# A change to a kernel

A Trainium2 kernel in raw Bass. Each change is traced through the code before it is run; then its result is given, and at the end why.

## The inputs

From the reference program:

~~~python
kernel_name = 'mk_hybrid_d1_jaxref_r4_7a97df'
~~~

The reference program's inputs, by name, type and shape:

~~~text
L0_attn_a_x: float32 [8, 512, 256]
L0_attn_a_c_attn_w: float32 [768, 256]
L0_attn_a_c_attn_b: float32 [768]
L0_attn_a_q2l_w: float32 [32, 16]
L0_attn_a_q2l_b: float32 [32]
L0_attn_a_kv2l_w: float32 [32, 16]
L0_attn_a_kv2l_b: float32 [32]
L0_attn_a_l2o_w: float32 [16, 32]
L0_attn_a_l2o_b: float32 [16]
L0_attn_a_wqk_w: float32 [32, 32]
L0_attn_a_wqk_b: float32 [32]
L0_attn_a_cproj_w: float32 [256, 256]
L0_attn_a_cproj_b: float32 [256]
L0_attn_b_gamma: float32 [256]
L0_attn_b_beta: float32 [256]
L0_attn_b_in_w: float32 [256, 1024]
L0_attn_b_conv_w: float32 [512, 4]
L0_attn_b_conv_b: float32 [512]
L0_attn_b_xproj_w: float32 [512, 96]
L0_attn_b_dt_w: float32 [64, 512]
L0_attn_b_dt_b: float32 [512]
L0_attn_b_A_log: float32 [512, 16]
L0_attn_b_D_skip: float32 [512]
L0_attn_b_conv_w_b: float32 [512, 4]
L0_attn_b_conv_b_b: float32 [512]
L0_attn_b_xproj_w_b: float32 [512, 96]
L0_attn_b_dt_w_b: float32 [64, 512]
L0_attn_b_dt_b_b: float32 [512]
L0_attn_b_A_log_b: float32 [512, 16]
L0_attn_b_D_skip_b: float32 [512]
L0_attn_b_merge_w: float32 [1024, 512]
L0_attn_b_out_w: float32 [512, 256]
L0_ffn_w_gate: float32 [704, 256]
L0_ffn_w_up: float32 [704, 256]
L0_ffn_w_down: float32 [256, 704]
~~~

## The kernel

This version passes the check below. Parts that the changes do not touch are left out, as marked.

~~~python
from contextlib import ExitStack
from itertools import chain
import numpy as np
import concourse.bass as bass
from concourse import mybir
from concourse.alu_op_type import AluOpType as ALU
ACT = mybir.ActivationFunctionType
AX = mybir.AxisListType
F32 = mybir.dt.float32
BF16 = mybir.dt.bfloat16
I32 = mybir.dt.int32
P = 128
B, T, C = 8, 512, 256
TT = T // P
CK = C // P
H, HD, L = 16, 16, 32
HL = H * L
MT = HL // P
F = 704
FT = (F + P - 1) // P
FR = F - (FT - 1) * P
FH = F // 2
BLK = 16
DI, DS, DC, DR = 512, 16, 4, 64
DT = DI // P
PAD = DC - 1
TP = T + 2 * PAD
XD = DR + 2 * DS
EPS = 1e-5
NP, NQ = 2 * DT, DS // 2
NU = NP * NQ
NK = B * NU
NG = B * NP
SLOTS, BS, CS = 4, 2, 3
ADDED, SHARED = range(21, 43), ()
YB = 2
SB = (3, 4, 5, 6, 7)
SCALE = float(L) ** -0.5
NEG = -1e30
MAGIC = 1.5 * 2.0 ** 22
EXPONENT = 0x7F800000
LEAST, MOST = -1e-22, 1e25
TIE = 1.0 + 2.0 ** -22
EXP_SET = "natural_log_exp_and_others"
class Steps:
    def __init__(self, sem, known):
        self.sem, self.known = sem, known
        self.n = 0
        self.names = {}
    def mark(self, *name):
        self.n += 1
        if name:
            self.names[name] = self.n
        return 1
    def at(self, *name):
        return self.known.get(name, 1)
    def table(self):
        return self.names
HEADS = [(r, m) for a in range(2) for m in range(MT) for r in (2 * a, 2 * a + 1)]
def attention_steps():
    order, at, ready_t, ready_p = [], {}, {}, {}
    def place():
        for t in sorted(ready_t):
            if len(order) >= ready_t[t]:
                ready_p[t] = len(order) + 4
                del ready_t[t]
                order.append(("T", t, 0, 0))
                return True
        for t in sorted(ready_p):
            if len(order) >= ready_p[t]:
                del ready_p[t]
                order.append(("P", t, 0, 0))
                return True
        return False
    for t in range(TT):
        n = T // ((t + 1) * P)
        for o in range(0, H, n):
            while o % 2 == 0 and place():
                pass
            at[t, o + n - 1] = len(order)
            order.append(("S", t, o, n))
        ready_t[t] = len(order) + 7
    while ready_t or ready_p:
        if not place():
            order.append(("N", 0, 0, 0))
    return order, at
STEPS, HEAD_AT = attention_steps()
NS = len(STEPS)
LAST = [HEAD_AT[t, H - 1] for t in range(TT)]
RING = {i: n for n, i in enumerate(i for i in range(NS) if STEPS[i][0] == "S")}
BY_RING = {n: i for i, n in RING.items()}
def before(i, kinds, stride):
    i -= stride
    while i >= 0 and STEPS[i][0] not in kinds:
        i -= stride
    return i
def earlier(i, n):
    return BY_RING.get(RING[i] - n, -1)
def mixed_with(i):
    kind, t, o, n = STEPS[i]
    return i if n > 1 or o % 2 else i + 1
MERGE_N, FFN_N, LAT_N, ATT_N, PREP_N = 18, 53, 26, NS + 3, 32
PREP_EARLY = 25
VISITS = {
    "merge": (1, 5, 4, 0, 1, 0, 1, 0, 1, 5),
    "ffn2": (2, 4, 0, 6, 0, 11, 2, 6, 3, 4, 3, 4, 3, 5),
    "lat": (1, 2, 2, 2, 1, 0, 3, 2, 4, 2, 0, 2, 0, 5, 0),
    "att": (0, 2, 2, 1, 1, 1, 2, 1, 0, 3, 1, 0, 2, 1, 4, 4, 1, 0, 0, 2, 1, 1,
            0, 3, 0, 2, 0, 4, 1, 1, 2, 1, 3, 1, 0, 4, 1, 2, 3, 0, 1, 3, 0, 0, 3),
    "ffn1": (5, 2, 7, 9, 2, 5, 3, 4, 2, 6, 5, 3),
    "early": (2, 3, 4, 0, 1, 1, 0, 0, 6, 0, 2, 6),
    "late": (1, 0, 0, 0, 0, 0, 0, 1, 1, 0, 4, 0, 0, 0, 0),
}
def pace(b):
    stages = ["merge"]
    if b >= 1:
        stages += ["ffn2"]
    if b + 1 < B:
        stages += ["lat", "att", "ffn1", "early", "late"]
    out = [n for s in stages for n in VISITS[s]]
    assert len(out) <= 2 * NU, len(out)
    return out + [0] * (2 * NU - len(out))
def advance(side, visits):
    for _ in range(visits):
        next(side)
def drain(side):
    for _ in side:
        pass
def hybrid_block(nc, known, d, out):
    with ExitStack() as ctx:
        def sb(name, shape, dt=F32):
            return ctx.enter_context(nc.sbuf_tensor("sb_" + name, shape, dt))
        def sem(name):
            return ctx.enter_context(nc.semaphore(name))
        def scratch(name, shape):
            return nc.dram_tensor(name, shape, F32, kind="Internal").ap()
        ident = sb("ident", [P, P])
        identb = sb("identb", [P, P], BF16)
        maskb = sb("maskb", [P, P], BF16)
        cos, sin = sb("cos", [P, T]), sb("sin", [P, T])
        ones = sb("ones", [L + 1, P])
        zerob = sb("zerob", [P, P], BF16)
        e16 = sb("e16", [1, 17])
        w_lat = [[sb(f"w_lat{w}{r}", [P, CK, HL]) for r in range(2)] for w in range(2)]
        b_lat = sb("b_lat", [P, 2 * 2 * MT])
        w_qk = sb("w_qk", [P, P])
        b_qk = sb("b_qk", [P, 1])
        w_v = sb("w_v", [P, CK, C])
        biases = sb("biases", [L + 1, C])
        b_v, b_proj = biases[0:1], biases[L:L + 1]
        w_proj = sb("w_proj", [P, MT, C])
        w_gu = sb("w_gu", [P, CK, 2 * F])
        w_down = sb("w_down", [P, FT, C])
        w_in = sb("w_in", [P, CK, 2 * DI])
        w_conv = sb("w_conv", [P, 2, DT, DC])
        b_conv = sb("b_conv", [P, 2, DT])
        w_x = sb("w_x", [P, 2, DT, XD])
        w_dt = sb("w_dt", [DR, 2, DI])
        b_dt = sb("b_dt", [P, 2, DT])
        neg_a = sb("neg_a", [P, 2, DT, DS])
        d_skip = sb("d_skip", [P, 2, DT])
        w_merge = sb("w_merge", [P, 2 * DT, DI])
        w_out = sb("w_out", [P, DT, C])
        gamma, beta = sb("gamma", [P, CK]), sb("beta", [P, CK])
        x, xin = sb("x", [P, TT, C]), sb("xin", [P, TT, C])
        stats = sb("stats", [P, 2, TT, 6])
        moment = sb("moment", [P, 2, 5, TT])
        mean, var, ve = sb("mean", [P, 2, TT]), sb("var", [P, 2, TT]), sb("ve", [P, 2, TT])
        rstd, rstd3, ve3 = sb("rstd", [P, 2, TT]), sb("rstd3", [P, TT]), sb("ve3", [P, TT])
        own_rows = sb("own_rows", [P, 4])
        minus_half, minus_one = sb("minus_half", [P, TT]), sb("minus_one", [P, 1])
        nmax, esum, einv = sb("nmax", [P, TT * H]), sb("esum", [P, TT * H]), sb("einv", [P, TT * H])
        NB, XB = F // BLK, 2 * C // BLK
        q_amax, q_s, q_r = sb("q_amax", [P, NB]), sb("q_s", [P, NB]), sb("q_r", [P, NB])
        qx_amax, qx_s, qx_r = sb("qx_amax", [P, 2, XB]), sb("qx_s", [P, 2, XB]), sb("qx_r", [P, 2, XB])
        ARENA = 29200
        arena = sb("arena", [P, ARENA])
        place = [0]
        def area(*shape, start=None, rows=P):
            if start is not None:
                place[0] = start
            n = int(np.prod(shape))
            a = place[0]
            place[0] += n
            assert place[0] <= ARENA, place[0]
            v = arena[0:rows, a:a + n]
            if len(shape) == 2:
                v = v.rearrange("p (a b) -> p a b", b=shape[1])
            if len(shape) == 3:
                v = v.rearrange("p (a b c) -> p a b c", b=shape[1], c=shape[2])
            return v
        ycat = area(2 * DT, T, start=0)
        soft = area(4, T)
        zt = soft[:, 3]
        dt, u, xcr = area(2, T), area(2, T), area(2, T)
        rows_b, rows_c = [area(2, T) for _ in range(BS)], [area(2, T) for _ in range(CS)]
        dBu = [area(2, T) for _ in range(SLOTS)]
        at_xT = place[0]
        xT, xh, xq = area(CK, T), area(TT, C), area(TT, C)
        W = place[0]
        lat = [area(MT, T, start=W), area(MT, T)]
        val = area(TT * C + HD)
        at_cs = place[0]
        cs, sn = area(2, T), area(2, T)
        pr, prT = area(2, T, start=at_cs), area(3, T)
        yT, einv_wide = area(T, start=at_xT), area(T)
        qz = area(MT, 4, P)
        qnx = [area(2 * C, start=W), area(2 * C)]
        sg, hh, qn, qm = area(F), area(F), area(F), area(F)
        qmx = sg[:, 0:2 * C]
        hq = area(2, F)
        hqT = area(2, FT, P)
        xs = area(DT, TP, start=W)
        xc = [area(DT, T), arena[:, at_xT + CK * T:W].rearrange("p (a b) -> p a b", b=T)]
        xds = [area(T, rows=XD), area(T, rows=XD)]
        zs = area(DT, T)
        zraw = zs
        yg = arena[:, W:W + DT * T].rearrange("p (a b) -> p a b", b=T)
        qn_w, qm_w = [area(F, start=0), area(F)], [area(F), area(F)]
        wat = area(3 * H, C, rows=HD)
        rows_gu = area(2 * F * CK)
        rows_d = area(CK * F)
        qk17, bq17 = area(2, 2 * L, rows=17), area(3 * H, rows=17)
        kv2l_a, l2oT, mt17 = area(17, rows=L), area(HD, rows=L), area(HD, rows=17)
        lob = area(HD, rows=1)
        a_log = area(2, DT * DS)
        psum = ctx.enter_context(nc.psum_tensor("banks", [P, 8, T], F32))
        rows_bc = scratch("rows_bc", (B, 2, 2 * DS, T))
        kept_x = scratch("kept_x", (B, P, TT, C))
        kept_zs = scratch("kept_zs", (B, P, DT, T))
        kept_xc = scratch("kept_xc", (B, 2, P, DT, T))
        kept_z = scratch("kept_z", (B, 2, P, DT, T))
        s_w, s_xin, s_out = sem("weights_loaded"), sem("x_loaded"), sem("out_stored")
        s_rows = [sem("b_c_rows_stored_0"), sem("b_c_rows_stored_1")]
        s_kept_x, s_kept_zs = sem("residual_stored"), sem("gate_stored")
        s_kept_xc = [sem("xc_stored_0"), sem("xc_stored_1")]
        s_kept_z = [sem("dt_input_stored_0"), sem("dt_input_stored_1")]
        s_x, s_yg = sem("residual_loaded"), sem("gate_loaded")
        s_zt = sem("dt_input_loaded")
        s_xcr = [sem("xc_loaded_0"), sem("xc_loaded_1")]
        s_b = [sem(f"b_spread_{i}") for i in range(BS)]
        s_c = [sem(f"c_spread_{i}") for i in range(CS)]
        V = Steps(sem("vector_steps"), known.get("V", {}))
        A = Steps(sem("scalar_steps"), known.get("A", {}))
        E = Steps(sem("tensor_steps"), known.get("E", {}))
        G = Steps(sem("gpsimd_steps"), known.get("G", {}))
        def col(ap, n):
            return ap.rearrange("(a p) -> p a", p=n)
        loads = [
            (ident[:, :], d["c_ident"]), (identb[:, :], d["c_identb"]), (maskb[:, :], d["c_mask"]),
            (cos[:, :], d["c_cos"]), (sin[:, :], d["c_sin"]),
            (ones[0:1, :], d["c_ones"]), (ones[L:L + 1, :], d["c_ones"]), (e16[:, :], d["c_e16"]),
            (wat, d["c_attn_w"].rearrange("(s j) c -> j s c", j=HD)),
            (bq17[0:HD], d["c_attn_b"].rearrange("(s j) -> j s", j=HD)),
            (bq17[HD:HD + 1], d["c_ones"][:, 0:3 * H]),
            (kv2l_a[:, 0:HD], d["kv2l_w"]), (kv2l_a[:, HD:HD + 1], d["kv2l_b"].rearrange("(a b) -> a b", b=1)),
            (l2oT, d["l2o_w"].rearrange("o l -> l o")),
            (lob, d["l2o_b"].rearrange("(a b) -> a b", a=1)),
            (b_proj, d["cproj_b"].rearrange("(a b) -> a b", a=1)),
            (w_in[:, :, :], d["in_w"].rearrange("(a p) n -> p a n", p=P)),
            (w_merge[:, :, :], d["merge_w"].rearrange("(a p) n -> p a n", p=P)),
            (w_out[:, :, :], d["out_w"].rearrange("(a p) n -> p a n", p=P)),
            (gamma[:, :], col(d["gamma"], P)), (beta[:, :], col(d["beta"], P)),
        ]
        for w, name in enumerate(("q2l", "kv2l")):
            loads += [(qk17[0:HD, w, 0:L], d[name + "_w"].rearrange("l j -> j l")),
                      (qk17[HD:HD + 1, w, 0:L], d[name + "_b"].rearrange("(a b) -> a b", b=1))]
        for r in range(4):
            loads += [(w_qk[L * r:L * r + L, L * r:L * r + L], d["wqk_w"].rearrange("m l -> l m")),
                      (b_qk[L * r:L * r + L, :], d["wqk_b"].rearrange("(a b) -> a b", b=1))]
            loads += [(w_proj[L * r:L * r + HD], d["cproj_t"].rearrange("(g j o) c -> j o g c", j=4, o=HD)[r])]
        rg = rows_gu.rearrange("p (a b) -> p a b", b=C)
        full = FT - 1
        loads += [
            (rg[:, 0:full], d["w_gate"][0:full * P].rearrange("(a p) c -> p a c", p=P)),
            (rg[0:FR, full], d["w_gate"][full * P:F]),
            (rg[FR:P, full], d["w_up"][0:P - FR]),
            (rg[:, FT:2 * full + 1], d["w_up"][P - FR:F].rearrange("(a p) c -> p a c", p=P)),
            (rows_d.rearrange("p (a b) -> p a b", b=F), d["w_down"].rearrange("(a p) f -> p a f", p=P)),
        ]
        for s, e in enumerate(("", "_b")):
            loads += [
                (w_conv[:, s], d["conv_w" + e].rearrange("(a p) k -> p a k", p=P)),
                (b_conv[:, s], col(d["conv_b" + e], P)),
                (w_x[:, s], d["xproj_w" + e].rearrange("(a p) n -> p a n", p=P)),
                (w_dt[:, s], d["dt_w" + e]),
                (b_dt[:, s], col(d["dt_b" + e], P)),
                (a_log[:, s].rearrange("p (a n) -> p a n", n=DS), d["A_log" + e].rearrange("(a p) n -> p a n", p=P)),
                (d_skip[:, s], col(d["D_skip" + e], P)),
            ]
        LOADED = 16 * len(loads)
        def by_block(ap):
            return ap.rearrange("p (a e) -> p a e", e=BLK)
        def by_scale(scales, n):
            return scales[:, 0:n // BLK].unsqueeze(2).to_broadcast([P, n // BLK, BLK])
        def weight_rows(i):
            return rows_gu[:, i * F:i * F + F] if i < 2 * CK else rows_d[:, (i - 2 * CK) * F:(i - 2 * CK) * F + F]
        def pair(tiles, which):
            return tiles[:, 2 * which:2 * which + 2].rearrange("p a b -> p (a b)")
        x_dram = d["x"].rearrange("b (t p) c -> b p t c", p=P)
        out_dram = out.rearrange("b (t p) c -> b p t c", p=P)
        def unit(K):
            b, k = divmod(K, NU)
            p, q = divmod(k, NQ)
            return b, p, q, p // DT, p % DT
        def added(K):
            return K % NU in ADDED
        def shared(K):
            return K % NU in SHARED
        def tile_at(t):
            return 9 + 8 * t
        def lat_banks(j):
            return (SB[0], SB[1]) if j in (0, 2, 4, 5, 6) else (SB[2], SB[3])
        LAT_AT = (4, 6, 8, 10, 12, 15, 18, 20)
        def prep_bank(m):
            return SB[(2 + m) % 4]
        def dt_bank(m):
            return (SB[0], SB[1], SB[3], SB[2])[m]
        block = ctx.enter_context(nc.Block())
        def idle(n):
            for _ in range(n):
                yield
        @block.sync
        def _(sp):
            sp.wait_ge(V.sem, V.at("cleared"))
            for dst, src in loads:
                sp.dma_start(dst, src, allow_slow_non_contiguous=True).then_inc(s_w, 16)
            def merge(c, n):
                latest = min((c + 2 if n is None else n) - 1, B - 1)
                for v in range(MERGE_N):
                    if v == 0:
                        if c == B - 1:
                            store_out(c - 1)
                            sp.wait_ge(s_out, 16 * c)
                        if latest >= 0:
                            done = 16 * (latest + 1)
                            sp.wait_ge(s_kept_x, done)
                            sp.wait_ge(s_kept_zs, done)
                            for s in range(2):
                                sp.wait_ge(s_kept_xc[s], done)
                                sp.wait_ge(s_kept_z[s], done)
                                sp.wait_ge(s_rows[s], done)
                        if n is not None:
                            if n >= 1:
                                sp.wait_ge(V.sem, V.at("attended", n - 1, TT - 1))
                            sp.dma_start(xin[:, :, :], x_dram[n]).then_inc(s_xin, 16)
                        if c is not None:
                            sp.dma_start(yg, kept_zs[c]).then_inc(s_yg, 16)
                            sp.dma_start(x[:, :, :], kept_x[c]).then_inc(s_x, 16)
                    yield
            def store_out(c):
                sp.wait_ge(V.sem, V.at("ffn_out", c, 1, TT - 1))
                sp.dma_start(out_dram[c], x[:, :, :]).then_inc(s_out, 16)
            def latents(n):
                for v in range(LAT_N):
                    if v == 3 and n >= 2:
                        store_out(n - 2)
                    yield
            def prep(n):
                for v in range(PREP_N):
                    if v == 6:
                        sp.wait_ge(G.sem, G.at("residual", n))
                        sp.dma_start(kept_x[n], x[:, :, :]).then_inc(s_kept_x, 16)
                    if v == 17:
                        sp.wait_ge(A.sem, A.at("z", n, DT - 1))
                        sp.dma_start(kept_zs[n], zs).then_inc(s_kept_zs, 16)
                    for s, first in ((0, 19), (1, 25)):
                        if v == first:
                            sp.wait_ge(A.sem, A.at("xc", n, s, DT - 1))
                            sp.dma_start(kept_xc[n, s], xc[s]).then_inc(s_kept_xc[s], 16)
                        if v == first + 2:
                            sp.wait_ge(A.sem, A.at("xds", n, s))
                            sp.dma_start(rows_bc[n, s], xds[s][DR:XD]).then_inc(s_rows[s], 16)
                        if v == first + 5:
                            sp.wait_ge(A.sem, A.at("zraw", n, s, DT - 1))
                            sp.dma_start(kept_z[n, s], zraw).then_inc(s_kept_z[s], 16)
                    yield
            def beside(c, n):
                yield from merge(c, n)
                if c is not None:
                    yield from idle(FFN_N)
                if n is not None:
                    yield from latents(n)
                    yield from idle(ATT_N + FFN_N)
                    yield from prep(n)
            def load_z(g):
                b, p = divmod(g, NP)
                s, m = divmod(p, DT)
                if g >= 1:
                    sp.wait_ge(G.sem, G.at("soft_sum", g - 1))
                sp.wait_ge(s_kept_z[s], 16 * (b + 1))
                sp.dma_start(zt, kept_z[b, s, :, m]).then_inc(s_zt, 16)
            def load_xc(g):
                b, p = divmod(g, NP)
                s, m = divmod(p, DT)
                if g >= 2:
                    sp.wait_ge(V.sem, V.at("ycat", g - 2))
                sp.wait_ge(s_kept_xc[s], 16 * (b + 1))
                sp.dma_start(xcr[:, g % 2], kept_xc[b, s, :, m]).then_inc(s_xcr[g % 2], 16)
            def spread_b(K):
                b, p, q, s, m = unit(K)
                if m == 0 and q == 0:
                    sp.wait_ge(s_rows[s], 16 * (b + 1))
                if K >= BS:
                    sp.wait_ge(G.sem, G.at("dBu", K - BS))
                rows = rows_bc[b, s, 2 * q:2 * q + 2]
                sp.dma_start(rows_b[K % BS], rows.unsqueeze(0).to_broadcast([P, 2, T])).then_inc(s_b[K % BS], 16)
            def spread_c(K):
                b, p, q, s, m = unit(K)
                if m == 0 and q == 0:
                    sp.wait_ge(s_rows[s], 16 * (b + 1))
                if K >= CS and shared(K - CS):
                    sp.wait_ge(G.sem, G.at("hc", K - CS))
                elif K >= CS:
                    sp.wait_ge(V.sem, V.at("hc", K - CS, 1))
                rows = rows_bc[b, s, DS + 2 * q:DS + 2 * q + 2]
                sp.dma_start(rows_c[K % CS], rows.unsqueeze(0).to_broadcast([P, 2, T])).then_inc(s_c[K % CS], 16)
            drain(beside(None, 0))
            load_z(0)
            load_xc(0)
            for K in range(BS):
                spread_b(K)
            for K in range(CS):
                spread_c(K)
            for K in range(BS, BS + 2):
                spread_b(K)
            load_z(1)
            for b in range(B):
                visits = pace(b)
                side = beside(b - 1 if b >= 1 else None, b + 1 if b + 1 < B else None)
                for k in range(NU):
                    K = b * NU + k
                    g, q = divmod(K, NQ)
                    advance(side, visits[2 * k])
                    if K + BS + 2 < NK:
                        spread_b(K + BS + 2)
                    if K + CS < NK:
                        spread_c(K + CS)
                    if q == 0 and g + 1 < NG:
                        load_xc(g + 1)
                    if q == NQ - 2 and g + 2 < NG:
                        load_z(g + 2)
                    advance(side, visits[2 * k + 1])
            drain(beside(B - 1, None))
            store_out(B - 1)
            sp.wait_ge(s_out, 16 * B)
        @block.vector
        def _(v):
            def after(n):
                v.wait_ge(V.sem, n)
            def amax(src, dst, *name):
                v.tensor_reduce(dst, by_block(src), AX.X, ALU.max, apply_absolute_value=True).then_inc(V.sem, V.mark())
            def scales(amax_, s):
                after(V.n)
                v.tensor_scalar(s, amax_, 1.0 / 6.0, 1e-12, ALU.mult, ALU.max).then_inc(V.sem, V.mark())
                after(V.n)
                v.tensor_scalar(amax_, s, TIE, None, ALU.mult).then_inc(V.sem, V.mark())
            def inverse(amax_, r):
                after(V.n)
                v.reciprocal(r, amax_).then_inc(V.sem, V.mark())
            def scaled(src, r, qn_, n):
                after(V.n)
                v.tensor_tensor(by_block(qn_), by_block(src), by_scale(r, n), ALU.mult).then_inc(V.sem, V.mark())
            def exponents(qn_, qm_):
                after(V.n)
                v.tensor_scalar(qm_.bitcast(I32), qn_.bitcast(I32), EXPONENT, None, ALU.bitwise_and
                                ).then_inc(V.sem, V.mark())
            def magic(qm_):
                after(V.n)
                v.tensor_scalar(qm_, qm_, 1.0, MAGIC, ALU.max, ALU.mult).then_inc(V.sem, V.mark())
            def add_magic(qn_, qm_):
                after(V.n)
                v.tensor_tensor(qn_, qn_, qm_, ALU.add).then_inc(V.sem, V.mark())
            def grid(qn_, qm_, *name):
                after(V.n)
                v.tensor_tensor(qn_, qn_, qm_, ALU.subtract).then_inc(V.sem, V.mark("grid", *name))
            def tile_stats(w, src, t):
                v.bn_stats(stats[:, w, t], src).then_inc(V.sem, V.mark())
            def moments(w):
                after(V.n)
                v.tensor_tensor(moment[:, w, 0], stats[:, w, :, 1], stats[:, w, :, 4], ALU.add).then_inc(V.sem, V.mark())
                v.tensor_tensor(moment[:, w, 1], stats[:, w, :, 1], stats[:, w, :, 4], ALU.subtract
                                ).then_inc(V.sem, V.mark())
                v.tensor_tensor(moment[:, w, 2], stats[:, w, :, 2], stats[:, w, :, 5], ALU.add).then_inc(V.sem, V.mark())
                after(V.n)
                v.tensor_scalar(mean[:, w], moment[:, w, 0], 0.5, None, ALU.mult).then_inc(V.sem, V.mark())
                v.scalar_tensor_tensor(moment[:, w, 3], moment[:, w, 1], 0.25, moment[:, w, 1], ALU.mult, ALU.mult
                                       ).then_inc(V.sem, V.mark())
            def variance(w, *name):
                after(V.n)
                v.scalar_tensor_tensor(var[:, w], moment[:, w, 2], 1.0 / C, moment[:, w, 3], ALU.mult, ALU.add
                                       ).then_inc(V.sem, V.mark())
                after(V.n)
                v.tensor_scalar(ve[:, w], var[:, w], EPS, None, ALU.add).then_inc(V.sem, V.mark("var", *name))
            def normalize(w, src, dst, t, *name):
                v.tensor_scalar(dst[:, t], src[:, t], mean[:, w, t:t + 1], rstd[:, w, t:t + 1], ALU.subtract, ALU.mult
                                ).then_inc(V.sem, V.mark(*name))
            def merge(c, n):
                for i in range(MERGE_N):
                    if n is not None:
                        if i == 1:
                            v.wait_ge(s_xin, 16 * (n + 1))
                        if i in (1, 2):
                            tile_stats(0, xin[:, 2 * i - 2], 2 * i - 2)
                            tile_stats(0, xin[:, 2 * i - 1], 2 * i - 1)
                        if i == 4:
                            moments(0)
                        if i == 5:
                            variance(0, n, "first")
                    if c is not None:
                        if i in (3, 6, 8, 11):
                            j = (3, 6, 8, 11).index(i)
                            v.wait_ge(E.sem, E.at("merged", c, j))
                            if j == 0:
                                v.wait_ge(s_yg, 16 * (c + 1))
                            v.tensor_tensor(yg[:, j], yg[:, j], psum[:, SB[j]], ALU.mult
                                            ).then_inc(V.sem, V.mark("yg", c, j))
                        if 13 <= i < 13 + TT:
                            t = i - 13
                            v.wait_ge(E.sem, E.at("mamba", c, t))
                            if t == 0:
                                v.wait_ge(s_x, 16 * (c + 1))
                            v.tensor_tensor(x[:, t], x[:, t], psum[:, SB[t], 0:C], ALU.add
                                            ).then_inc(V.sem, V.mark("mixed_in", c, t))
                        if 14 <= i < 14 + TT:
                            v.wait_ge(V.sem, V.at("mixed_in", c, i - 14))
                            tile_stats(1, x[:, i - 14], i - 14)
                    yield
            def ffn(b, f):
                for i in range(FFN_N):
                    if i == 0:
                        moments(1)
                        variance(1, b, "ffn", f)
                    if i in (2, 5):
                        w = i // 3
                        if w == 0:
                            v.wait_ge(G.sem, G.at("rstd", b, "ffn", f))
                        normalize(1, x, xh, 2 * w)
                        normalize(1, x, xh, 2 * w + 1)
                    for w, first in ((0, 2), (1, 6)):
                        if i == first:
                            after(V.n)
                            amax(pair(xh, w), qx_amax[:, w])
                            scales(qx_amax[:, w], qx_s[:, w])
                        if i == first + 1:
                            inverse(qx_amax[:, w], qx_r[:, w])
                            scaled(pair(xh, w), qx_r[:, w], qnx[w], 2 * C)
                            exponents(qnx[w], qmx)
                        if i == first + 2:
                            magic(qmx)
                            add_magic(qnx[w], qmx)
                        if i == first + 3:
                            grid(qnx[w], qmx, b, f, "x", w)
                    for t in range(TT):
                        d = i - tile_at(t)
                        if d == 5:
                            v.wait_ge(E.sem, E.at("up", b, f, t))
                            v.wait_ge(A.sem, A.at("silu", b, f, t))
                            v.tensor_tensor(hh.rearrange("p (a b) -> p a b", b=FH),
                                            sg.rearrange("p (a b) -> p a b", b=FH),
                                            psum[:, SB[2]:SB[3] + 1, 0:FH], ALU.mult).then_inc(V.sem, V.mark("h", b, f, t))
                        if d == 6:
                            if t >= 1:
                                v.wait_ge(G.sem, G.at("hq", b, f, t - 1))
                            v.wait_ge(V.sem, V.at("h", b, f, t))
                            amax(hh, q_amax[:, :])
                            scales(q_amax[:, :], q_s[:, :])
                        if d == 7:
                            inverse(q_amax[:, :], q_r[:, :])
                            scaled(hh, q_r, qn, F)
                        if d == 8:
                            exponents(qn, qm)
                            magic(qm)
                        if d == 9:
                            add_magic(qn, qm)
                        if d == 10:
                            grid(qn, qm, b, f, "h", t)
                        if d == 18:
                            v.wait_ge(E.sem, E.at("down", b, f, t))
                            v.tensor_tensor(x[:, t], x[:, t], psum[:, SB[4], 0:C], ALU.add
                                            ).then_inc(V.sem, V.mark("ffn_out", b, f, t))
                        if d == 19 and f == 0:
                            v.wait_ge(V.sem, V.at("ffn_out", b, f, t))
                            tile_stats(1, x[:, t], t)
                    yield
            def latents(n):
                for i in range(LAT_N):
                    if i == 0:
                        v.wait_ge(G.sem, G.at("rstd", n, "first"))
                        for t in range(TT):
                            normalize(0, xin, xh, t, "normed", n, t)
                    for j, first in enumerate(LAT_AT):
                        w, m = divmod(j, MT)
                        for r, (to, table) in enumerate(((cs, cos), (sn, sin))):
                            if i == first + 1 + r:
                                v.wait_ge(E.sem, E.at("lat_ps", n, j, r))
                                if j >= 2:
                                    v.wait_ge(G.sem, G.at("lat", n, j - 2))
                                at = (2 * w + r) * MT + m
                                v.scalar_tensor_tensor(to[:, j % 2], psum[:, lat_banks(j)[r]], b_lat[:, at:at + 1],
                                                       table[:, :], ALU.add, ALU.mult
                                                       ).then_inc(V.sem, V.mark("rope", n, j, r))
                    yield
            def attention(n):
                for i in range(ATT_N):
                    if 0 <= i - 1 < NS:
                        kind, t, o, ne = STEPS[i - 1]
                        bank = SB[(i - 1) % 3]
                        if kind == "S":
                            kl, at = (t + 1) * P, t * H + o
                            v.wait_ge(E.sem, E.at("score", n, i - 1))
                            v.tensor_reduce(nmax[:, at:at + ne],
                                            psum[:, bank, 0:ne * kl].rearrange("p (e k) -> p e k", k=kl),
# ... lines 614 to 668 left out
            def beside(c, n):
                yield from merge(c, n)
                if c is not None:
                    yield from ffn(c, 1)
                if n is not None:
                    yield from latents(n)
                    yield from attention(n)
                    yield from ffn(n, 0)
                    yield from prep(n)
            def make_ycat(g):
                b, p = divmod(g, NP)
                s, m = divmod(p, DT)
                v.wait_ge(E.sem, E.at("summed", g * NQ + NQ - 1))
                if p == 0 and b >= 1:
                    v.wait_ge(E.sem, E.at("merged", b - 1, DT - 1))
                v.scalar_tensor_tensor(ycat[:, p], xcr[:, g % 2], d_skip[:, s, m:m + 1], psum[:, YB],
                                       ALU.mult, ALU.add).then_inc(V.sem, V.mark("ycat", g))
# ... lines 686 to 717 left out
            for b in range(B):
                visits = pace(b)
                side = beside(b - 1 if b >= 1 else None, b + 1 if b + 1 < B else None)
                for k in range(NU):
                    K = b * NU + k
# ... lines 723 to 734 left out
                    for e in range(1 if shared(K) else 2):
                        if e == 0:
                            v.wait_ge(s_c[K % CS], 16 * (K // CS + 1))
                        v.wait_ge(V.sem, V.at("scan", K, e))
                        v.tensor_tensor(dBu[K % SLOTS][:, e], psum[:, e], rows_c[K % CS][:, e], ALU.mult
                                        ).then_inc(V.sem, V.mark("hc", K, e))
                    if q == 0 and g >= 1:
                        make_ycat(g - 1)
# ... lines 743 to 746 left out
        def _(g):
            def power(dst, src, *name):
                g.wait_ge(V.sem, V.at(*name[1:]))
                nc.gpsimd.tensor_tensor(dst, src, minus_half[:, :], ALU.pow).then_inc(G.sem, G.mark(*name[0]))
            def merge(c, n):
                for i in range(MERGE_N):
                    if i == 6 and n is not None:
                        power(rstd[:, 0], ve[:, 0], ("rstd", n, "first"), "var", n, "first")
                    yield
# ... lines 756 to 788 left out
            def spread_heads(n, t, a):
                nc.gpsimd.tensor_tensor(qz[:, :, 2 * a:2 * a + 2],
                                        lat[0][:, :, t * P:t * P + P].unsqueeze(2).to_broadcast([P, MT, 2, P]),
                                        own_rows[:, 2 * a:2 * a + 2].unsqueeze(1).unsqueeze(3).to_broadcast([P, MT, 2, P]),
                                        ALU.mult).then_inc(G.sem, G.mark("qz", n, t, a))
            def attention(n):
                for i in range(ATT_N):
                    for t in range(1, TT):
                        for a in range(2):
                            at = HEAD_AT[t - 1, 8 * a + 7]
                            if i == at + 1:
                                g.wait_ge(E.sem, E.at("score", n, at))
                                spread_heads(n, t, a)
                    yield
            def prep(n):
                for i in range(PREP_N):
                    if i == 1:
                        power(rstd[:, 1], ve[:, 1], ("rstd", n, "prep"), "var", n, "prep")
                    if i == 3:
                        power(rstd3[:, :], ve3[:, :], ("rstd3", n), "var3", n)
                    if i == 5:
                        nc.gpsimd.tensor_tensor(x[:, :, :], x[:, :, :], xh[:, :, :], ALU.add
                                                ).then_inc(G.sem, G.mark("residual", n))
                    yield
            def beside(c, n):
                yield from merge(c, n)
                if c is not None:
                    yield from ffn(c, 1)
                if n is not None:
                    yield from latents(n)
                    yield from attention(n)
                    yield from ffn(n, 0)
                    yield from prep(n)
            def soft_sums(p):
                g.wait_ge(A.sem, A.at("soft_back", p))
                nc.gpsimd.tensor_tensor(soft[:, 1], soft[:, 1], soft[:, 3], ALU.add).then_inc(G.sem, G.mark("soft_sum", p))
                nc.gpsimd.tensor_tensor(soft[:, 0], soft[:, 0], soft[:, 2], ALU.subtract
                                        ).then_inc(G.sem, G.mark("soft_rest", p))
            def make_dt(p):
                if p >= 2:
                    g.wait_ge(A.sem, A.at("dA", (p - 2) * NQ + NQ - 1, 1))
                g.wait_ge(G.sem, G.at("soft_rest", p))
                nc.gpsimd.tensor_tensor(dt[:, p % 2], soft[:, 0], soft[:, 1], ALU.add).then_inc(G.sem, G.mark("dt", p))
            def make_u(p):
                edge = 0 if p % NP < DT else T - 1
                g.wait_ge(G.sem, G.at("dt", p))
                g.wait_ge(s_xcr[p % 2], 16 * (p // 2 + 1))
                nc.gpsimd.tensor_tensor(u[:, p % 2], dt[:, p % 2], xcr[:, p % 2], ALU.mult).then_inc(G.sem, G.mark("u", p))
                g.wait_ge(G.sem, G.at("u", p))
                nc.gpsimd.memset(dt[:, p % 2, edge:edge + 1], MOST).then_inc(G.sem, G.mark("edge", p))
            def make_dBu(K):
                p = K // NQ
                g.wait_ge(s_b[K % BS], 16 * (K // BS + 1))
                if K >= SLOTS:
                    g.wait_ge(E.sem, E.at("summed", K - SLOTS))
                if K % NQ == 0:
                    g.wait_ge(G.sem, G.at("u", p))
                nc.gpsimd.tensor_tensor(dBu[K % SLOTS], u[:, p % 2].unsqueeze(1).to_broadcast([P, 2, T]), rows_b[K % BS],
                                        ALU.mult).then_inc(G.sem, G.mark("dBu", K))
            def weigh_state(K):
                g.wait_ge(V.sem, V.at("scan", K, 1))
                g.wait_ge(s_c[K % CS], 16 * (K // CS + 1))
                nc.gpsimd.tensor_tensor(dBu[K % SLOTS][:, 1], dBu[K % SLOTS][:, 1], rows_c[K % CS][:, 1], ALU.mult
                                        ).then_inc(G.sem, G.mark("hc", K))
            def add_states(K):
                g.wait_ge(V.sem, V.at("hc", K, 1))
                nc.gpsimd.tensor_tensor(dBu[K % SLOTS][:, 0], dBu[K % SLOTS][:, 0], dBu[K % SLOTS][:, 1], ALU.add
                                        ).then_inc(G.sem, G.mark("pair", K))
# ... lines 857 to 866 left out
            for b in range(B):
                visits = pace(b)
                side = beside(b - 1 if b >= 1 else None, b + 1 if b + 1 < B else None)
                for k in range(NU):
                    K = b * NU + k
# ... lines 872 to 889 left out
        def _(a):
            def copy(dst, src, *name):
                nc.scalar.activation(dst, src, ACT.Copy).then_inc(A.sem, A.mark(*name))
# ... lines 893 to 969 left out
                def tap(s, m):
                    o = 0 if s == 0 else 2 * PAD
                    nc.scalar.activation(xc[s][:, m], xs[:, m, o:o + T], ACT.Identity, bias=b_conv[:, s, m:m + 1],
                                         scale=w_conv[:, s, m, 0:1]).then_inc(A.sem, A.mark("tap", n, s, m))
# ... lines 974 to 1013 left out
            def beside(c, n):
                yield from idle(MERGE_N)
                if c is not None:
                    yield from ffn(c, 1)
                if n is not None:
                    yield from latents(n)
                    yield from attention(n)
                    yield from ffn(n, 0)
                    yield from prep(n)
# ... lines 1023 to 1042 left out
            for c in range(FT):
                M = P if c < FT - 1 else FR
                copy(w_down[0:M, c], psum[0:M, c // 2, (c % 2) * C:(c % 2) * C + C], "set_up")
            nc.scalar.preload_act_table_set(EXP_SET)
            def soft_in(p):
                b, i = divmod(p, NP)
                s, m = divmod(i, DT)
                a.wait_ge(s_zt, 16 * (p + 1))
                if p >= 1:
                    a.wait_ge(G.sem, G.at("dt", p - 1))
                nc.scalar.activation(soft[:, 0], zt, ACT.Abs, bias=b_dt[:, s, m:m + 1]
                                     ).then_inc(A.sem, A.mark("soft_abs", p))
                nc.scalar.activation(soft[:, 1], zt, ACT.Relu, bias=b_dt[:, s, m:m + 1]
                                     ).then_inc(A.sem, A.mark("soft_relu", p))
            def soft_exp(p):
                a.wait_ge(A.sem, A.at("soft_abs", p))
                nc.scalar.activation(soft[:, 0], soft[:, 0], ACT.Exp, scale=-1.0).then_inc(A.sem, A.mark("soft_exp", p))
                a.wait_ge(A.sem, A.at("soft_exp", p))
                nc.scalar.activation(soft[:, 2], soft[:, 0], ACT.Identity, bias=1.0).then_inc(A.sem, A.mark("soft_one", p))
            def soft_ln(p):
                a.wait_ge(A.sem, A.at("soft_one", p))
                nc.scalar.activation(soft[:, 3], soft[:, 2], ACT.Ln).then_inc(A.sem, A.mark("soft_ln", p))
                a.wait_ge(A.sem, A.at("soft_ln", p))
                nc.scalar.activation(soft[:, 2], soft[:, 2], ACT.Identity, bias=minus_one[:, :]
                                     ).then_inc(A.sem, A.mark("soft_back", p))
            def factors(K, e):
                b, p, q, s, m = unit(K)
                if q == 0 and e == 0:
                    a.wait_ge(G.sem, G.at("edge", K // NQ))
                if K >= 1 and e == 1 and shared(K - 1):
                    a.wait_ge(V.sem, V.at("scan", K - 1, e))
                elif K >= 1:
                    a.wait_ge(V.sem, V.at("hc", K - 1, e))
                nc.scalar.activation(psum[:, e], dt[:, (K // NQ) % 2], ACT.Exp,
                                     scale=neg_a[:, s, m, 2 * q + e:2 * q + e + 1]).then_inc(A.sem, A.mark("dA", K, e))
# ... lines 1078 to 1083 left out
            for b in range(B):
                visits = pace(b)
                side = beside(b - 1 if b >= 1 else None, b + 1 if b + 1 < B else None)
                for k in range(NU):
                    K = b * NU + k
# ... lines 1089 to 1103 left out
        def _(pe):
            def accumulate(dst, pairs, *name):
                for i, (lhs, rhs) in enumerate(pairs):
                    mm = pe.matmul(dst, lhs, rhs, start=(i == 0), stop=(i == len(pairs) - 1))
                if name:
                    mm.then_inc(E.sem, E.mark(*name))
            def turn(dst, src, *name):
                mm = pe.transpose(dst, src, ident[0:src.shape[0], 0:src.shape[0]])
                if name:
                    mm.then_inc(E.sem, E.mark(*name))
            summing = [False]
            def keep_busy():
                if summing[0]:
                    pe.matmul(psum[:, YB], zerob[:, :], identb[:, :].unsqueeze(1).to_broadcast([P, T // P, P]),
                              start=False, stop=False)
# ... lines 1119 to 1141 left out
            def ffn(b, f):
                for i in range(FFN_N):
# ... lines 1144 to 1154 left out
                    for t in range(TT):
# ... lines 1156 to 1168 left out
                        if d in (12, 14):
# ... lines 1170 to 1178 left out
                            for c in (range(4), range(4, FT))[half]:
                                M = P if c < FT - 1 else FR
# ... lines 1181 to 1324 left out
            def beside(c, n):
                yield from merge(c, n)
                if c is not None:
                    yield from ffn(c, 1)
                if n is not None:
                    yield from latents(n)
                    yield from attention(n)
                    yield from ffn(n, 0)
                    yield from prep(n)
            def state_sum(K):
# ... lines 1335 to 1340 left out
                for e in range(last + 1):
                    if e == 1 and shared(K):
                        pe.wait_ge(G.sem, G.at("hc", K))
                    elif not added(K):
                        pe.wait_ge(V.sem, V.at("hc", K, e))
                    mm = pe.matmul(psum[:, YB], ident[:, :], dBu[K % SLOTS][:, e],
                                   start=(q == 0 and e == 0), stop=(q == NQ - 1 and e == last))
# ... lines 1348 to 1384 left out
            for c in range(FT):
                M = P if c < FT - 1 else FR
# ... lines 1387 to 1393 left out
            for b in range(B):
                visits = pace(b)
                side = beside(b - 1 if b >= 1 else None, b + 1 if b + 1 < B else None)
                for k in range(NU):
                    K = b * NU + k
# ... lines 1399 to 1405 left out
def constants():
# ... lines 1407 to 1409 left out
    tile4 = lambda a: np.ascontiguousarray(np.tile(np.repeat(a, 2, axis=-1).T, (P // L, 1)).astype(np.float32))
# ... lines 1411 to 1423 left out
def kernel(**inputs):
# ... lines 1425 to 1433 left out
    for _ in range(2):
        nc = bacc.Bacc("TRN2", target_bir_lowering=False, num_devices=1)
        d = {n: nc.dram_tensor("in_" + n, a.shape, mybir.dt.from_np(a.dtype), kind="ExternalInput").ap()
             for n, a in data.items()}
        out = nc.dram_tensor("out_x", (B, T, C), F32, kind="ExternalOutput").ap()
# ... lines 1439 to 1442 left out
~~~

## The check

Each version is built for the chip and then run in the instruction-level simulator with its race detector on. The run must end, and the outputs must be finite and agree with the reference within bounds. A version can fail by a data race, a semaphore race, a deadlock, NaN or inf, wrong values, a read of memory that it has not written, or a refusal by the build. The simulator fills memory that was never written with NaN and refuses most reads of bytes that still belong to an earlier tile.

## Change 1, to the kernel above

~~~diff
--- before.py
+++ after.py
@@ -32,7 +32,7 @@
 NK = B * NU
 NG = B * NP
 SLOTS, BS, CS = 4, 2, 3
-ADDED, SHARED = range(21, 43), ()
+ADDED, SHARED = (), (5, 7, 9, 11) + tuple(range(43, NU, 2))
 YB = 2
 SB = (3, 4, 5, 6, 7)
 SCALE = float(L) ** -0.5
@@ -410,6 +410,7 @@
                 if m == 0 and q == 0:
                     sp.wait_ge(s_rows[s], 16 * (b + 1))
                 if K >= CS and shared(K - CS):
+                    sp.wait_ge(V.sem, V.at("hc", K - CS, 0))
                     sp.wait_ge(G.sem, G.at("hc", K - CS))
                 elif K >= CS:
                     sp.wait_ge(V.sem, V.at("hc", K - CS, 1))
~~~

### Trace

1. Hunks in order.
   - Hunk 1: `ADDED` goes from `range(21, 43)` to `()`. `SHARED` goes from `()` to 5, 7, 9, 11 and odd 43 to 63, since `NU = NP * NQ = 8 * 8 = 64`. This touches `dBu` slots, `rows_c`, PSUM banks 0, 1 and `YB`, and the V and G counts.
   - Hunk 2: in `spread_c`, the shared branch gains `sp.wait_ge(V.sem, V.at("hc", K - CS, 0))` on the sync queue.

2. Who computes what at a shared unit, K=5? Vector runs `for e in range(1 if shared(K) else 2)`, so it marks `("hc", 5, 0)` only. `weigh_state(5)` waits for `V.at("scan", 5, 1)` and for `s_c[2] >= 16 * 2`, then multiplies `dBu[1][:, 1]` by `rows_c[2][:, 1]` in place and marks G `("hc", 5)`. Both operands are SBUF, as GpSimd requires, because the Trainium skill's PSUM page gives GpSimd no PSUM access. The scan must therefore leave e=1 in `dBu`; the scan lines are left out.

3. Does refilling `rows_c` overrun a reader? `rows_c[2]` holds K=5, and K=8 overwrites both halves by DMA. Vector reads half 0, finishing at `("hc", 5, 0)`, and GpSimd reads half 1, finishing at G `("hc", 5)`. Without hunk 2 only the GpSimd read would be awaited; GpSimd waits for scan (5, 1), which does not cover the later hc (5, 0). Hunk 2 supplies that edge. For K=12 the predecessor is 9, shared, and the same pair applies. For K=10 the predecessor is 7, also shared. For K=9 it is 6, not shared, and `("hc", 6, 1)` follows `("hc", 6, 0)` on V's count.

4. Is the new name marked? `V.mark("hc", K, e)` runs with e=0 for every K, so the lookup gets a real count on the second build rather than the default 1.

5. Could `s_c` be met by a different increment? The slot's next increment comes only from `spread_c(K + CS)`. That is issued after V hc (K, 0) and G hc (K), each of which follows its own engine's wait on `s_c[K % CS]`. K=5 waits at 32 on slot 2, and the increment to 48 comes after both waits, so no intermediate count is ambiguous.

6. Does ACT overwrite bank 1 too early? `factors(6, 1)` takes the branch `shared(K - 1)` and waits for `("scan", 5, 1)`. Vector does no hc multiply out of `psum[:, 1]` for K=5, so the scan is the last reader. `factors(6, 0)` still waits for `("hc", 5, 0)`. Across a batch, K=64 has predecessor 63, and `shared` uses `K % NU`, giving 63, shared: the same branch is taken.

7. Does the tensor engine read finished halves? `state_sum(5)` takes e=0 through `elif not added(K)` to V `("hc", 5, 0)`, and e=1 to G `("hc", 5)`. With `ADDED` empty no unit should use `pair`; the definition of `last` is left out. `stop` at `e == last` with q=7 holds at units 7, 47, 55 and 63, which are shared too. `make_ycat` waits for `summed`, after those matmuls.

8. Is a `dBu` slot rewritten too soon? `make_dBu(9)` waits for `("summed", 5)`, which follows the matmul on both halves. That covers PE, and through it the in-place GpSimd write.

9. Can the waits form a cycle? `summed(5)` needs G hc (5), so GpSimd must issue `weigh_state(5)` before `make_dBu(9)`. Sync at iteration 5 issues `spread_b(9)` before `spread_c(8)`, and `spread_b(9)` needs `dBu(7)`, whose own slot needs only `summed(3)`. `weigh_state(5)` needs `s_c` for 5, issued at iteration 2. No printed edge closes a ring. The GpSimd loop placing `weigh_state` is left out.

10. Is the end covered? K=511 maps to 63, shared. Its weighing must be emitted in the loop or after it, and those lines are left out. The printed part shows no lack: `spread_c` stops at `K + CS < NK`, and `make_ycat` needs only `summed`.

11. What goes with removing `ADDED`? Units 21 to 42 drop `add_states` and its `pair` mark. Both halves are then summed by PE behind `("hc", K, 0)` and `("hc", K, 1)`, as units 0 to 4 already are. The sum into `YB` is the same in value up to fp32 rounding order.

12. Weighing: the riskiest new access is the DMA refill of `rows_c` while two engines read its halves, and the added wait on `("hc", K - CS, 0)` beside the G wait closes it. The residual risk lies in the unseen GpSimd placement and tail. The printed lines point to a pass.

Verdict before the run: it passes the check (chance of passing: 79 in 100).

### Result

The version passed the check. It also gave the right result on a Trainium2 chip.

## Why change 1 passed

A near version failed with a data race:

~~~text
RaceCondition: Single-core race (core 0)
WRITE(sb_arena) without proper synchronization with prior op READ(sb_arena) which is DVE instruction #318, but this WRITE is only synchronized with DVE instructions through #313. The current op is SDMA packets on HWDGE queue of SP (qSPDynamicHW) engines 0,1,2,3,4,5,6,7,8,9,10,11,12,13,14,15 (#88 on engine 0).
Prior Instruction I-3447 : DVE TensorTensor wait:S[vector_steps]>=312 out=[dt.float32@sb_arena_set+15360:[[29200, 128], [1, 512]]] in=[dt.float32@banks_set:[[4096, 128], [1, 512]], dt.float32@sb_arena_set+13312:[[29200, 128], [1, 512]]] op=AluOpType.mult  update:S[vector_steps]++1
[cut]
~~~

From that version to this one:

~~~diff
--- before.py
+++ after.py
@@ -411,4 +411,5 @@
                     sp.wait_ge(s_rows[s], 16 * (b + 1))
                 if K >= CS and shared(K - CS):
+                    sp.wait_ge(V.sem, V.at("hc", K - CS, 0))
                     sp.wait_ge(G.sem, G.at("hc", K - CS))
                 elif K >= CS:
~~~

The weakest place is the refill of `rows_c` by `spread_c`. With `SHARED` filled, a shared unit's row slot has two readers on two engines: Vector multiplies half 0, and GpSimd multiplies half 1 in `weigh_state`. The wait on `G.at("hc", K - CS)` orders the DMA after GpSimd's read. On Vector's count that read itself waited only for `V.at("scan", K, 1)`, and Vector issues the `hc` multiply for e=0 after that scan.

The near version lacked `sp.wait_ge(V.sem, V.at("hc", K - CS, 0))`. Its message names the pair. The prior read takes `sb_arena_set+13312`, which the `area` calls give as `rows_c[2][:, 0]`, and writes +15360, which is `dBu[1][:, 0]`. Slot 2 of 3 and slot 1 of 4 mean K ≡ 5 mod 12; K=5 is likely, so the write would be `spread_c(8)`. The DMA was ordered only through DVE #313, likely scan (5, 1), while the read was #318.

In the kernel before the change `SHARED` was `()`, so the `elif` awaited `("hc", K - CS, 1)`, which follows `("hc", K - CS, 0)` in Vector's count. The deciding rule comes from the message and the code: a DMA refill needs an order after every reader, and an earlier instruction's count does not cover a later one.

The trace in hindsight. Step 3 decided it: it names the half-0 read and says that GpSimd's wait on scan (5, 1) "does not cover the later hc (5, 0)", which is the edge the near version's message reports missing. The counts hold: `s_c` 32 then 48, the `summed(5)` wait for unit 9, and 511 mod 64 = 63. In step 10 "needs only `summed`" is true for the last group, where p = 7; a group with p = 0 and b >= 1 also waits for `merged`. Steps 2, 6, 7, 9 and 10 lean on left-out lines: the scan, `last`, and where `weigh_state` is called. The pass settles those doubts for this run, and the chip run gave the right result.

To carry over. When part of a buffer's reading moves to a second engine, check that the DMA refilling it waits for the last read on each engine; a wait on the second engine alone is enough only if that engine's own wait reaches past the first engine's read and not merely an earlier instruction.
